# A change to a kernel

A Trainium2 kernel in raw Bass for eight cores. Each change is traced through the code before it is run; then its result is given, and at the end why.

## The inputs

From the reference program:

~~~python
kernel_name = 'mk_adaln_d1_jaxref_r8_4d2b70'
~~~

The reference program's inputs, by name, type and shape, before any split over the cores:

~~~text
L0_attn_x: float32 [8, 512, 128]
L0_attn_Wqkv: float32 [384, 128]
L0_attn_Wg: float32 [16, 128]
L0_attn_bg: float32 [16]
L0_attn_Wb: float32 [16, 128]
L0_attn_bb: float32 [16]
L0_attn_Wout: float32 [128, 128]
L0_ffn_norm1_w: float32 [128]
L0_ffn_norm2_w: float32 [128]
L0_ffn_wq: float32 [128, 128]
L0_ffn_wk: float32 [128, 128]
L0_ffn_wv: float32 [128, 128]
L0_ffn_wo: float32 [128, 128]
L0_ffn_router_w: float32 [128, 8]
L0_ffn_sh_gate: float32 [128, 256]
L0_ffn_sh_up: float32 [128, 256]
L0_ffn_sh_down: float32 [256, 128]
L0_ffn_e_gate: float32 [8, 128, 256]
L0_ffn_e_up: float32 [8, 128, 256]
L0_ffn_e_down: float32 [8, 256, 128]
L0_c: float32 [8, 128]
L0_wmod: float32 [128, 768]
~~~

## The kernel

This version passes the check below. Parts that the changes do not touch are left out, as marked.

~~~python
from contextlib import ExitStack
import concourse.bass as bass
from concourse import mybir
F32 = mybir.dt.float32
BF16 = mybir.dt.bfloat16
F32R = mybir.dt.float32r
ALU = mybir.AluOpType
ACT = mybir.ActivationFunctionType
AX = mybir.AxisListType.X
AXY = mybir.AxisListType.XY
P = 128
def adaln_block(nc, x, c, wmod, w_in, w_out, biases, w_attn, w_rout, norms, w_experts, out):
    T, D = x.shape
    H = (w_in.shape[1] - 3 * D) // 2
    DH = D // H
    NT = T // P
    E = w_rout.shape[1]
    FF = w_experts.shape[2] // 3
    NF = FF // P
    NE = E + 1
    LN_EPS, RMS_EPS, L2_EPS = 1e-5, 1e-6, 1e-12
    SCALE = float(DH) ** -0.5
    assert D == P and NT * P == T
    NSEG = P // H
    L = T // NSEG
    C = DH
    N = L // C
    R = 2 * DH
    HALF = N // 2
    WARM_START = 10
    WARM_H = 4
    WARM_SCORES = 1
    WARM_NORM = 4
    RHS_AT = 2
    DIAGONALS_AT = 5
    FACTORS_AFTER = (0, 0, 1, 1, 2, 1, 1, 2)
    assert sum(FACTORS_AFTER) == C
    NO = 4
    QPART = (0, 0, 0, 1, 1, 2)
    KPART = (0, 1, 2, 0, 1, 0)
    ROWS = DH * len(QPART)
    MROWS = 3
    NP = H // 2
    HT, TPH = T // 2, NT // 2
    NU = 2 * TPH
    PLACED = 3
    GP = 3
    GC = DH + 1
    NM = NE * NF
    LAG = 8
    NGU = 4
    FIRST_WEIGHED = (4, 7)
    WPARTS = 2
    rows_dram = nc.dram_tensor("score_rows", [2, NP - PLACED, 2, DH, len(QPART), T], BF16, kind="Internal").ap()
    comb_dram = nc.dram_tensor("combine_rows", [2, TPH * E, P], F32, kind="Internal").ap()
    top = ExitStack()
    with top:
        def sem(name):
            return top.enter_context(nc.semaphore(name))
        def sb(name, shape, dt=F32, stack=top):
            return stack.enter_context(nc.sbuf_tensor(name, shape, dt))
        psum = top.enter_context(nc.psum_tensor("psum", [P, 8, 512], F32))
        def bank(i):
            return psum[:, i, :]
# ... lines 65 to 157 left out
        with ExitStack() as gdn:
            def gb(name, shape, dt=F32):
                return sb(name, shape, dt, gdn)
# ... lines 161 to 169 left out
            PPS = sum(N * (C - j) * R for j in range(C))
# ... lines 171 to 198 left out
            TB = C * HALF * R * DH
# ... lines 200 to 204 left out
            SS, SD = (NSEG - 1) * DH * DH, (NSEG - 1) * D
# ... lines 206 to 223 left out
        def fb(name, shape, dt=F32):
            return sb(name, shape, dt, ffn)
# ... lines 226 to 241 left out
        NX = 4
# ... lines 243 to 245 left out
        after = ex[:, :, :, :].rearrange("p b k t -> p (b k t)")
        SL = max(NGU * HT, 2 * 2 * HT)
        sl = after[:, 0:NGU * HT].rearrange("p (b t) -> p b t", t=HT)
        cb = (cb_first, after[:, SL:SL + E * HT].rearrange("p (e t n) -> p e t n", e=E, n=P))
        NH = 32
        hid = fb("hid", [P, NH, HT])
# ... lines 252 to 288 left out
        s_ring = sem("ring_units")
# ... lines 290 to 293 left out
        s_rel_dve = sem("ring_released_dve")
# ... lines 295 to 297 left out
        s_ex = sem("exponentials")
        s_pv = sem("weighted_values")
        s_ct = sem("weighted_values_out")
        s_ctx = sem("context")
# ... lines 302 to 314 left out
        s_sl = sem("silu")
# ... lines 316 to 319 left out
        s_prod = sem("silu_times_up")
# ... lines 321 to 325 left out
        s_fin = sem("block_out")
        s_st = sem("stored")
        s_normw = sem("norm_weights_scaled")
        NWA, NWF = 3, 3
        turns = [(h, p) for h in range(2) for p in range(NP)]
        NW = len(turns)
        groups = []
# ... lines 333 to 338 left out
        TAIL = (("context_rows", 1, 4), ("output_projection", 3, 5), ("residual", 4, 5), ("rms", 5, 6),
# ... lines 340 to 344 left out
        LAST_SLOT = max(at for _, at, _ in TAIL)
        FIRST_TAIL = (NP + 2) * NU + 4
        def tail_at(h, slot):
            return [(kind, h, 0) for kind, *at in TAIL if at[h] == slot]
        def attention_window(w):
            steps = []
            for i in range(NU):
                steps += tail_at(0, w * NU + i - FIRST_TAIL)
                if w + 1 < PLACED and i in (0, 2):
                    steps.append(("place_q" if i == 0 else "place_k", w + 1, 0))
                if i % 2 == 0 and 0 <= w - 3 < NW:
                    steps.append(("values", w - 3, i // 2))
                    if i == 2 and w - 3 == groups[group_of[w - 3]][-1]:
                        steps.append(("weighted", group_of[w - 3], 0))
                if i % 2 == 1 and 0 <= w - 2 < NW:
                    steps.append(("shifted", w - 2, i // 2))
                if i == 2 and 0 <= w - 1 < NW:
                    steps += [("split", w - 1, 0), ("maxima", w - 1, 0)]
                    if w >= 2 and w - 2 < WPARTS * NE:
                        steps.append(("weights_low", (w - 2) // WPARTS, (w - 2) % WPARTS))
                    steps.append(("beside", w - 1, 0))
                if i == 3 and 0 <= w - 3 < NW and w - 3 == groups[group_of[w - 3]][-1]:
                    steps.append(("context", group_of[w - 3], 0))
                if i == 2 and w % WPARTS == 1 and w // WPARTS < NE:
                    steps.append(("weights_high", w // WPARTS, 0))
                if w < NW:
                    steps.append(("scores", w, i))
            return steps
        def expert_steps():
            last = NW - 1
            steps = [("values", last, 0)]
            for slot in range((NW + 2) * NU - FIRST_TAIL, LAST_SLOT + 1):
                steps += tail_at(0, slot)
            steps += [("gate_up", 0, 0), ("values", last, 1), ("weighted", len(groups) - 1, 0), ("silu", 0, 0), ("gate_up", 1, 0), ("silu", 1, 0)]
            weighed = 0
            for u in range(2 * NM + LAG):
                if 2 <= u < 2 * NM:
                    steps += [("gate_up", u, 0), ("silu", u, 0)]
                if u == 2:
                    steps.append(("context", len(groups) - 1, 0))
                steps += tail_at(1, u)
                for h in range(2):
                    late = u - h * NM - FIRST_WEIGHED[h] + 1
                    limit = min(h * NM + NF + max(2 * late, 0), (h + 1) * NM, u)
                    while h * NM <= weighed < limit:
                        if weighed % NM >= NF:
                            steps.append(("weigh", weighed, 0))
                        weighed += 1
                if u >= LAG:
                    steps.append(("down", u - LAG, 0))
                if u - LAG == NM + 1:
                    steps.append(("down_out", 0, 0))
                if u - LAG == NM + 9:
                    steps.append(("block_out", 0, 0))
            return steps + [("down_out", 1, 0), ("block_out", 1, 0)]
        order = [("place_q", 0, 0), ("place_k", 0, 0)]
        for w in range(NW + 2):
            order += attention_window(w)
        left = [step for e in range(NE) for step in [("weights_high", e, 0)] + [("weights_low", e, i) for i in range(WPARTS)] if step not in order]
        order += left
        order += expert_steps()
        readers = {"place_q": (s_rel_act, "place_q"), "place_k": (s_rel_act, "place_k"), "maxima": (s_rel_act, "maxima"),
                   "scores": (s_rel_dve, "scores"), "context": (s_rel_dve, "context"),
                   "context_rows": (s_rel_act, "context_rows"), "output_projection": (s_rel_dve, "residual"),
                   "h2_rows": (s_rel_act, "h2_rows"), "logits": (s_rel_dve, "best_logit"),
                   "combine_rows": (s_rel_dve, "combine_out"), "block_out": (s_rel_dve, "block_out")}
        second_down = ("down", NM, 0)
        ring = [u for u in order if u[0] in readers or u == second_down]
        place_of = {u: i for i, u in enumerate(ring)}
        def released(u):
            reader, kind = readers[u[0]]
            until = order.index((kind, u[1], u[2])) + 1
            kinds = [k for r, k in readers.values() if r is reader]
            return reader, sum(s[0] in kinds for s in order[:until])
        def ring_bank(u):
            return bank(place_of[u] % 3)
        def tiles(h):
            return range(h * TPH, (h + 1) * TPH)
        def half_of(h):
            return slice(h * HT, (h + 1) * HT)
        def head(g):
            return slice(64 * g, 64 * (g + 1))
        block = top.enter_context(nc.Block())
        @block.sync
        def _(sp):
# ... lines 430 to 439 left out
            def store(i, first, n, part, broadcast, ready, value):
                sp.wait_ge(ready, value)
                src = parts[PLACED * 2 * DH:P, i, part:part + 1, :] if broadcast else parts[PLACED * 2 * DH:P, i, part:part + n, :]
                if broadcast and n > 1:
                    src = src.broadcast_to([P - PLACED * 2 * DH, n, T])
                dst = rows_dram[i].rearrange("p g d r t -> (p g d) r t")
                sp.dma_start(dst[:, first:first + n, :], src).then_inc(s_stored[i], 16)
            store(0, 0, 3, 0, True, s_p1, 1)
            store(1, 5, 1, 0, True, s_p1, 2)
# ... lines 449 to 463 left out
            for h in range(2):
# ... lines 465 to 467 left out
                if h:
                    sp.wait_ge(s_pv, 2 * NW)
                spread = comb_dram[h].rearrange("(t e) n -> e t n", e=E)
                per = E // 4
# ... lines 472 to 479 left out
        def _(pool):
            done = [0]
            def link(ins):
                done[0] += 1
                ins.then_inc(s_pch, 1)
                pool.wait_ge(s_pch, done[0])
# ... lines 486 to 494 left out
            pool.wait_ge(s_const, 3 + E)
            def root(s_from, value, src, small, dst, s_to):
                n = dst.shape[1]
                pool.wait_ge(s_from, value)
                link(pool.tensor_tensor(above[:, 0:n], src, eps_wide[:, small, 0:n], ALU.add))
                pool.tensor_tensor(dst, above[:, 0:n], minus_half[:, 0:n], ALU.pow).then_inc(s_to, 1)
# ... lines 501 to 541 left out
            for i, plan in enumerate((QPART, KPART)):
                for r, part in enumerate(plan):
                    dst = place[:, i, part].rearrange("p j (g c) -> p j g c", g=2)[:, :, :, r:ROWS:len(QPART)]
                    pool.tensor_copy(dst, heads).then_inc(s_place, 1)
            for n in range(1, N):
# ... lines 547 to 555 left out
            pool.memset(mpad[:, :, :, :], 0.0).then_inc(s_place, 1)
            pool.wait_ge(s_place, 1 + GP + 2 * len(QPART))
            pool.wait_ge(s_pps, 2)
            link(pool.memset(qs[:, PLACED:NP, :], 0.0))
            link(pool.memset(ks[:, PLACED:NP, :], 1.0))
            pool.sem_inc(s_rows_set, 1)
            root(s_var2, NT, mv[:, :, 1], 0, rstd[:, :], s_rstd2)
            root(s_rms, NT, sums[:, :], 1, rstd_f[:, :], s_rmss)
            def split_maxima(w):
                pool.wait_ge(*released(("scores", w, NU - 1)))
                if w >= 2:
                    pool.wait_ge(s_ring, place_of[("maxima", w - 2, 0)] + 1)
                hi, mid, lo = (mpad[:, w % 2].rearrange("p t (g c) -> p t g c", g=2)[:, :, :, ROWS + i] for i in range(MROWS))
                m, a, b = negm[:, w % 2], mrest[:, w % 2, 0], mrest[:, w % 2, 1]
                link(pool.tensor_copy(hi, m))
                link(pool.tensor_tensor(a, m, hi, ALU.subtract))
                link(pool.tensor_copy(mid, a))
                pool.tensor_tensor(lo, a, mid, ALU.subtract).then_inc(s_mpart, 1)
            def maxima_beside(w):
                h, p = turns[w]
                pool.wait_ge(*released(("maxima", w, 0)))
                if p >= PLACED:
                    pool.wait_ge(s_spread[0], 32)
                pool.tensor_tensor(qs[:, p, half_of(h)], mrows[:, w % 2, :], qs[:, p, half_of(h)], ALU.add).then_inc(s_beside, 1)
            def weights_low(e, i):
                pool.wait_ge(s_whi, e + 1)
                piece = slice(i * 2 * FF // WPARTS, (i + 1) * 2 * FF // WPARTS)
                pool.tensor_tensor(w_lo[:, e, piece], w_raw[:, e % 2, piece], w_hi[:, e, piece], ALU.subtract).then_inc(s_wlo, 1)
            def weigh(u):
                h, e = u // NM, u % NM // NF - 1
                if u % NF == 0 and e % (E // 4) == 0:
                    pool.wait_ge(s_cld[h][e // (E // 4)], 16 * (E // 4))
                pool.wait_ge(s_prod, u + 1)
                pool.tensor_tensor(hid[:, u % NH, :], hid[:, u % NH, :], cb[h][:, e].rearrange("p t n -> p (t n)"), ALU.mult).then_inc(s_wtd[h], 1)
            for kind, a, b in order:
                if kind == "split":
# ... lines 592 to 607 left out
        def _(act):
            act.dma_start(c_col[:, :], c).then_inc(s_c, 16)
            act.dma_start(wmod_sb[:, :], wmod).then_inc(s_c, 16)
            act.wait_ge(s_c, 32)
            act.activation(c_silu[:, :], c_col[:, :], ACT.Silu).then_inc(s_silu, 1)
            act.wait_ge(s_mod, 2)
            act.activation(rows[:, :, :].rearrange("p j d -> p (j d)"), bank(0), ACT.Copy).then_inc(s_rows, 1)
# ... lines 615 to 618 left out
            for g in (0, 2):
                act.wait_ge(s_proj, g + 1)
                src = psum[0:L, 2 * g:2 * g + 2, :]
                act.activation(qkv[:, :, 2 * g:2 * g + 2, :].rearrange("p s g d -> p g s d"),
                               src[:, :, 0:3 * D].rearrange("p g (s d) -> p g s d", s=3), ACT.Copy).then_inc(s_qkv_act, 1)
                act.activation(gates[:, :, 2 * g:2 * g + 2, :].rearrange("p s g d -> p g s d"),
                               src[:, :, 3 * D:3 * D + 2 * H].rearrange("p g (s d) -> p g s d", s=2), ACT.Copy).then_inc(s_qkv_act, 1)
            act.activation(pause[:, :], scale_shift[:, 0:1], ACT.Sigmoid)
            for i in range(2):
# ... lines 628 to 640 left out
            for f in range(2):
# ... lines 642 to 644 left out
                if f == 0:
                    act.activation(sh[:, 1], src[:, 0].rearrange("p k r -> p r k"), ACT.Copy).then_inc(s_tbo, 1)
                lo = 1 - f
                act.activation(sprod[:, at + lo:at + HALF, 0:DH, :, DH], src[:, lo:, :, 0:DH].rearrange("p n k r -> p n r k"), ACT.Copy).then_inc(s_tbo, 1)
                act.wait_ge(s_pps, f + 1)
                act.activation(py[:, at:at + HALF].rearrange("p n i r -> p (n i r)"), bank(2 + f), ACT.Copy).then_inc(s_py, 1)
# ... lines 651 to 657 left out
            def by_token_out(turn, g):
                act.wait_ge(s_t1, turn + 1)
                dst = tok16[:, g // 2, :, :, 4 * (g % 2):4 * (g % 2) + 4].rearrange("t s h r -> t r (s h)")
                act.activation(dst, psum[0:L, g, :].rearrange("t (r c) -> t r c", r=4), ACT.Copy).then_inc(s_tok, 1)
# ... lines 662 to 683 left out
                act.activation(parts[:, i, 0, :], bank(3 + i), ACT.Copy).then_inc(s_p1, 1)
            for i in range(2):
                act.wait_ge(s_rest, i + 1)
                act.activation(parts[:, i, 1, :], rest[:, i, :], ACT.Copy).then_inc(s_p2, 1)
            def placed_q(p):
                u = ("place_q", p, 0)
                act.wait_ge(s_ring, place_of[u] + 1)
                act.activation(qs[:, p, :], ring_bank(u), ACT.Copy).then_inc(s_rel_act, 1)
            def placed_k(p):
                u = ("place_k", p, 0)
                act.wait_ge(s_ring, place_of[u] + 1)
                own = head(0) if p == 0 else slice(0, P)
                act.activation(ks[own, p, :], ring_bank(u)[own], ACT.Identity, bias=ones_rows[own, 0:1]).then_inc(s_rel_act, 1)
            def maxima_out(w):
                u = ("maxima", w, 0)
                act.wait_ge(s_ring, place_of[u] + 1)
                if w >= 2:
                    act.wait_ge(s_beside, w - 1)
                act.activation(mrows[:, w % 2, :], ring_bank(u)[:, 0:HT], ACT.Copy).then_inc(s_rel_act, 1)
            def exponentials(n):
                act.wait_ge(s_x2, n + 1)
                if n >= NX:
                    act.wait_ge(s_pv, n - NX + 1)
                act.activation(ex[:, n % NX], psum[:, 3 + 2 * (n % 2):5 + 2 * (n % 2), :], ACT.Exp, scale=SCALE).then_inc(s_ex, 1)
            def weighted(g):
                if g == len(groups) - 1:
                    act.activation(pause[:, :], eps_wide[:, 0, 0:1], ACT.Silu)
                act.wait_ge(s_pv, 2 * groups[g][-1] + 2)
                if g >= 2:
                    act.wait_ge(s_ring, place_of[("context", g - 2, 0)] + 1)
                act.activation(ct[:, g % 2, :], bank(7)[:, 0:HT], ACT.Copy).then_inc(s_ct, 1)
            def weights_high(e):
                act.wait_ge(s_we[e % 2], 16 * (e // 2 + 1))
                act.activation(w_hi[:, e, :], w_raw[:, e % 2, :], ACT.Copy).then_inc(s_whi, 1)
            def context_rows_out(h):
                u = ("context_rows", h, 0)
                act.wait_ge(s_ring, place_of[u] + 1)
                act.activation(ctxT[:, half_of(h)], ring_bank(u)[:, 0:HT], ACT.Copy).then_inc(s_rel_act, 1)
            def squares(h):
                for tt in tiles(h):
                    act.wait_ge(s_x3, tt + 1)
                    act.activation(t512[:, tt, :], x3[:, tt, :], ACT.Square, accum_out=sums[:, tt:tt + 1]).then_inc(s_rms2, 1)
            def h2_rows_out(h):
                u = ("h2_rows", h, 0)
                act.wait_ge(s_ring, place_of[u] + 1)
                act.activation(h2T[:, half_of(h)], ring_bank(u)[:, 0:HT], ACT.Copy, scale=norm_w[:, 1:2]).then_inc(s_rel_act, 1)
                act.wait_ge(*released(u))
                act.activation(h2_hi[:, half_of(h)], h2T[:, half_of(h)], ACT.Copy).then_inc(s_h2hi, 1)
            def silu(u):
                act.wait_ge(s_gu, u + 1)
                act.activation(sl[:, u % NGU, :], bank(3 + u % NGU)[:, 0:HT], ACT.Silu).then_inc(s_sl, 1)
            for kind, a, b in order:
                if kind == "place_q":
                    placed_q(a)
                elif kind == "place_k":
                    placed_k(a)
                elif kind == "maxima":
                    maxima_out(a)
                elif kind == "shifted":
                    exponentials(2 * a + b)
                elif kind == "weighted":
                    weighted(a)
                elif kind == "weights_high":
                    weights_high(a)
# ... lines 748 to 753 left out
                elif kind == "logits_tanh":
                    act.wait_ge(s_lgm, a + 1)
                    act.activation(th[:, 0], lg_less[:, :], ACT.Tanh, scale=0.5).then_inc(s_lge, 1)
                elif kind == "difference_tanh":
                    act.wait_ge(s_dd, a + 1)
                    act.activation(r1[:, 5, :], r1[:, 4, :], ACT.Tanh, scale=0.5).then_inc(s_de, 1)
                elif kind == "silu":
                    silu(a)
                elif kind == "down_out":
                    act.wait_ge(s_dn, (a + 1) * NM)
                    src = ring_bank(second_down) if a else bank(7)
                    act.activation(dT[:, half_of(a)], src[:, 0:HT], ACT.Copy, scale=gb_col[:, 0:1]).then_inc(s_dT, 1)
        @block.vector
        def _(dve):
            count = [0]
            def link(ins):
                count[0] += 1
                ins.then_inc(s_vch, 1)
                dve.wait_ge(s_vch, count[0])
# ... lines 773 to 805 left out
            for g in (1, 3):
                dve.wait_ge(s_proj, g + 1)
                src = psum[0:L, 2 * g:2 * g + 2, :]
                dve.tensor_copy(qkv[:, :, 2 * g:2 * g + 2, :].rearrange("p s g d -> p g s d"),
                                src[:, :, 0:3 * D].rearrange("p g (s d) -> p g s d", s=3)).then_inc(s_qkv_dve, 1)
                dve.tensor_copy(gates[:, :, 2 * g:2 * g + 2, :].rearrange("p s g d -> p g s d"),
                                src[:, :, 3 * D:3 * D + 2 * H].rearrange("p g (s d) -> p g s d", s=2)).then_inc(s_qkv_dve, 1)
            for i in range(2):
                dve.wait_ge(s_sq, i + 1)
# ... lines 815 to 821 left out
            def decay(k):
                link(dve.tensor_tensor(flat[:, :, k * C:C * C:C + 1], flat[:, :, (k - 1) * C:(C - 1) * C:C + 1], a[:, :, k:C], ALU.mult))
# ... lines 824 to 864 left out
            for n in range(1, N):
                if n in (1, HALF):
                    dve.wait_ge(s_tbo, 2 if n == 1 else 3)
                link(dve.tensor_tensor(sprod[:, n, :, :, 0:DH], sh[:, n].unsqueeze(2).broadcast_to([P, R, DH, DH]),
                                       transfer[n // HALF][:, n % HALF, :, DH:R].unsqueeze(1).broadcast_to([P, R, DH, DH]), ALU.mult))
# ... lines 870 to 888 left out
            def row_of(j):
                return rows[:, j, :].unsqueeze(1).broadcast_to([P, NT, D])
# ... lines 891 to 918 left out
            def values_out(j):
                for tt in range(NT):
                    pairs = v_ext[:, tt].rearrange("p (j g) c -> p j g c", g=2)[:, j:NP:GP, :, GC * j:GC * j + DH]
                    dve.tensor_copy(pairs, bank(5).rearrange("p (t j g d) -> p t j g d", t=NT, g=2, d=DH)[:, tt, j:NP:GP]).then_inc(s_v, 1)
            dve.wait_ge(s_place, 1 + GP + 2 * len(QPART))
            dve.wait_ge(s_vp, 1)
            for j in range(GP - 1):
                values_out(j)
            u = ("place_k", 0, 0)
            dve.wait_ge(s_ring, place_of[u] + 1)
            dve.tensor_scalar(ks[head(1), 0, :], ring_bank(u)[head(1)], ones_rows[head(1), 0:1], None, ALU.add).then_inc(s_k0, 1)
            values_out(GP - 1)
            def row_maximum(w, i):
                u = ("scores", w, i)
                dve.wait_ge(s_ring, place_of[u] + 1)
                if i == 0 and w >= 2:
                    dve.wait_ge(s_mpart, w - 1)
                dve.tensor_reduce(negm[:, w % 2, i // 2, i % 2:i % 2 + 1], ring_bank(u), AX, ALU.max, negate=True).then_inc(s_rel_dve, 1)
            def context(g):
                u = ("context", g, 0)
                h, first = turns[groups[g][0]]
                n = 2 * len(groups[g])
                dve.wait_ge(s_ring, place_of[u] + 1)
                got = ring_bank(u)[:, 0:TPH * 2 * GP * GC].rearrange("p (t h c) -> p t h c", t=TPH, c=GC)[:, :, 0:n]
                link(dve.reciprocal(rc[:, :, 0:n], got[:, :, :, DH]))
                mine = ctx[:, h * TPH:(h + 1) * TPH, 2 * first * DH:(2 * first + n) * DH]
                link(dve.tensor_tensor(mine.rearrange("p t (h d) -> p t h d", d=DH),
                                       got[:, :, :, 0:DH], rc[:, :, 0:n].unsqueeze(3).broadcast_to([P, TPH, n, DH]), ALU.mult))
                dve.sem_inc(s_rel_dve, 1)
                dve.sem_inc(s_ctx, 1)
            def residual(h):
                u = ("output_projection", h, 0)
                dve.wait_ge(s_ring, place_of[u] + 1)
                for tt in tiles(h):
                    at = tt % TPH * D
                    dve.tensor_tensor(x3[:, tt, :], xf[:, tt, :], ring_bank(u)[:, at:at + D], ALU.add).then_inc(s_x3, 1)
                dve.wait_ge(s_x3, (h + 1) * TPH)
                dve.sem_inc(s_rel_dve, 1)
            def rms_scale(h):
                dve.wait_ge(s_rms2s, h + 1)
                for tt in tiles(h):
                    dve.tensor_scalar(xr[:, tt, :], x3[:, tt, :], rstd_f[:, tt:tt + 1], None, ALU.mult).then_inc(s_xr2, 1)
            def h2_rest(h):
                dve.wait_ge(s_h2hi, h + 1)
                dve.tensor_tensor(h2_lo[:, half_of(h)], h2T[:, half_of(h)], h2_hi[:, half_of(h)], ALU.subtract).then_inc(s_h2lo, 1)
            def wide(i):
                return r1[:, i, :].unsqueeze(2).broadcast_to([P, TPH, E])
            def first_of(pick):
                link(dve.tensor_reduce(r1[:, 1, :], pick, AX, ALU.max))
                link(dve.tensor_tensor(pick, pick, wide(1), ALU.is_equal))
            def best_logit(h):
                u = ("logits", h, 0)
                dve.wait_ge(s_ring, place_of[u] + 1)
                lg = ring_bank(u)[:, 0:TPH * E].rearrange("p (t e) -> p t e", t=TPH)
                link(dve.tensor_reduce(r1[:, 1, :], lg, AX, ALU.max))
                link(dve.tensor_tensor(less, lg, wide(1), ALU.subtract))
                dve.sem_inc(s_rel_dve, 1)
            def find_first():
                link(dve.scalar_tensor_tensor(rt[:, 2], less, 0.0, rank[:, :, :], ALU.is_ge, ALU.mult))
                first_of(rt[:, 2])
            def second_logit():
                link(dve.scalar_tensor_tensor(rt[:, 3], rt[:, 2], -3e38, less, ALU.mult, ALU.add))
                link(dve.tensor_reduce(second, rt[:, 3], AX, ALU.max))
                dve.sem_inc(s_lgm, 1)
            def find_second():
                link(dve.tensor_tensor(rt[:, 4], rt[:, 3], second.unsqueeze(2).broadcast_to([P, TPH, E]), ALU.is_equal))
                link(dve.tensor_tensor(rt[:, 4], rt[:, 4], rank[:, :, :], ALU.mult))
            def halves():
                link(dve.tensor_tensor(rt[:, 0], rt[:, 2], rt[:, 4], ALU.add))
                link(dve.tensor_tensor(rt[:, 1], rt[:, 4], rt[:, 2], ALU.subtract))
                link(dve.tensor_scalar(rt[:, 0], rt[:, 0], 0.5, None, ALU.mult))
            def exponents(h):
                dve.wait_ge(s_lge, h + 1)
                link(dve.tensor_scalar(th[:, 1], th[:, 0], -1.0, 1.0, ALU.mult, ALU.add))
                link(dve.reciprocal(th[:, 1], th[:, 1]))
                link(dve.scalar_tensor_tensor(th[:, 2], th[:, 0], 1.0, th[:, 1], ALU.add, ALU.mult))
            def difference():
                link(dve.tensor_reduce(r1[:, 2, :], th[:, 2, 0:TPH * E].rearrange("p (t e) -> p t e", e=E), AX, ALU.add))
                link(dve.reciprocal(r1[:, 2, :], r1[:, 2, :]))
                link(dve.scalar_tensor_tensor(r1[:, 4, :], th[:, 2, TPH * E:], 1.0, r1[:, 2, :], ALU.subtract, ALU.mult))
                dve.sem_inc(s_dd, 1)
            def combine(h):
                dve.wait_ge(s_de, h + 1)
                link(dve.scalar_tensor_tensor(rt[:, 1], rt[:, 1], 0.5, wide(5), ALU.mult, ALU.mult))
                link(dve.tensor_tensor(comb[:, :, :], rt[:, 0], rt[:, 1], ALU.add))
                dve.sem_inc(s_cm, 1)
            def combine_out(h):
                u = ("combine_rows", h, 0)
                dve.wait_ge(s_ring, place_of[u] + 1)
                if h:
                    dve.wait_ge(s_cst, 16)
                link(dve.tensor_copy(combT[:, :], ring_bank(u)[0:TPH * E, 0:P]))
                dve.sem_inc(s_rel_dve, 1)
                dve.sem_inc(s_cmT, 1)
            def product(u):
                dve.wait_ge(s_sl, u + 1)
                if u >= NH:
                    dve.wait_ge(s_dn, u - NH + 1)
                dve.tensor_tensor(hid[:, u % NH, :], bank(3 + u % NGU)[:, HT:2 * HT], sl[:, u % NGU, :], ALU.mult).then_inc(s_prod, 1)
            def weigh(u):
                h, e = u // NM, u % NM // NF - 1
                if u % NF == 0 and e % (E // 4) == 0:
                    dve.wait_ge(s_cld[h][e // (E // 4)], 16 * (E // 4))
                dve.wait_ge(s_prod, u + 1)
                dve.tensor_tensor(hid[:, u % NH, :], hid[:, u % NH, :], cb[h][:, e].rearrange("p t n -> p (t n)"), ALU.mult).then_inc(s_wtd[h], 1)
            def block_out(h):
                u = ("block_out", h, 0)
                dve.wait_ge(s_y0, h + 1)
                dve.wait_ge(s_ring, place_of[u] + 1)
                for tt in tiles(h):
                    at = tt % TPH * P
                    dve.tensor_tensor(x_tok[:, tt, :], x_tok[:, tt, :], ring_bank(u)[:, at:at + P], ALU.add).then_inc(s_fin, 1)
            for kind, a, b in order:
                if kind == "scores":
                    row_maximum(a, b)
                elif kind == "context":
                    context(a)
                elif kind == "residual":
                    residual(a)
# ... lines 1038 to 1055 left out
                elif kind == "difference":
                    difference()
                elif kind == "combine":
                    combine(a)
                elif kind == "combine_out":
                    combine_out(a)
                elif kind == "silu":
                    product(a)
                elif kind == "weigh" and a >= NM:
                    weigh(a)
                elif kind == "block_out":
                    block_out(a)
        @block.tensor
        def _(pe):
            def keep_warm(n, dst, rhs):
                for _ in range(n):
                    pe.matmul(dst, ident[:, :], rhs, start=True, stop=True)
# ... lines 1073 to 1075 left out
            pe.wait_ge(s_silu, 1)
            for i, j in enumerate((0, 1, 5)):
                last = pe.matmul(bank(1)[:, i:i + 1], wmod_sb[:, j * D:(j + 1) * D], c_silu[:, 0:1], start=(i == 0), stop=True, skip_group_check=True)
            last.then_inc(s_mod, 1)
# ... lines 1080 to 1095 left out
            def lanes_of(b, comp):
                for d in range(DH):
                    src = qkv[:, comp].rearrange("p s (h d) -> p d (s h)", d=DH)[:, d, :]
                    last = pe.transpose(bank(b)[:, d * L:(d + 1) * L], src, ident[0:L, 0:L])
                last.then_inc(s_lanes, 1)
# ... lines 1101 to 1106 left out
            def decay_diagonals():
                pe.wait_ge(s_gdiag, 1)
                pe.wait_ge(s_kn, 1)
                pe.wait_ge(s_qraw, 1)
                for f in range(2):
                    pe.matmul(bank(f), ident[:, :], gdiag[:, f * HALF:(f + 1) * HALF].rearrange("p n k r -> p (n k r)"), start=True, stop=False, skip_group_check=True)
# ... lines 1113 to 1118 left out
            def transfer_term(i):
                for f in range(2):
                    pe.wait_ge(s_tb, 2 * i + f + 1)
                    last = pe.matmul(bank(f), ident[:, :], tb[:, f, i].rearrange("p n k r -> p (n k r)"), start=False, stop=(i == C - 1), skip_group_check=True)
                    if i == C - 1:
                        last.then_inc(s_tbs, 1)
            def output_factor(f, j):
                half = slice(f * HALF, (f + 1) * HALF)
                dst = bank(2 + f).rearrange("p (n i r) -> p n i r", n=HALF, r=R)
                pe.wait_ge(s_pp, j + 1)
                pe.matmul(dst[:, :, j:C, :], ident[:, :], pp[j][:, half], start=(j == 0), stop=False, skip_group_check=True)
                if j == C - 1:
                    pe.wait_ge(s_qg, 1)
                    pe.matmul(dst[:, :, :, DH:R], ident[:, :], qg[:, half], start=False, stop=True, skip_group_check=True).then_inc(s_pps, 1)
# ... lines 1133 to 1139 left out
            def own_outputs(f):
                own = py[:, f * HALF:(f + 1) * HALF].rearrange("p n i r -> p (n i) r")
                pe.wait_ge(s_py, f + 1)
                if f == 0:
                    pe.wait_ge(s_amc, 1)
                dst = bank(4 + f).rearrange("p (t r) -> p t r", r=R)
                pe.matmul(dst[:, :, 0:DH], ident[:, :], own[:, :, 0:DH], start=True, stop=False, skip_group_check=True)
                if f == 0:
                    pe.matmul(dst[:, 0:C, DH:R], ident[:, :], own[:, 0:C, DH:R], start=False, stop=False, skip_group_check=True)
            def outputs(n):
                f, at = n // HALF, n % HALF * C
                dst = bank(4 + f).rearrange("p (t r) -> p t r", r=R)[:, at:at + C, :]
                pe.wait_ge(s_op, n)
                for k in range(DH):
                    last = pe.matmul(dst, ident[:, :], oprod[:, n % NO, k], start=False, stop=(k == DH - 1), skip_group_check=True)
                last.then_inc(s_ops_step, 1)
# ... lines 1156 to 1195 left out
            def by_token(b, lhsT, rhs, n=D):
                for tt in range(NT):
                    last = pe.matmul(bank(b)[:, tt * n:(tt + 1) * n], lhsT[:, tt * P:(tt + 1) * P], rhs, start=(tt == 0), stop=True, skip_group_check=True)
                return last
# ... lines 1200 to 1213 left out
            by_token(5, hTf, w_attn_sb[:, 2, :]).then_inc(s_vp, 1)
            def take(u):
                i = place_of[u]
                if i >= 3:
                    pe.wait_ge(*released(ring[i - 3]))
                return ring_bank(u)
            def placement(kind, p):
                i = 0 if kind == "place_q" else 1
                dst = take((kind, p, 0))
                pe.wait_ge(s_p3[i], 1)
                pe.wait_ge(s_place, 1 + GP + 2 * len(QPART))
                for part in range(3):
                    last = pe.matmul(dst, place[:, i, part, p, :], parts[:, i, part, :], start=(part == 0), stop=(part == 2))
                last.then_inc(s_ring, 1)
            def scores(w, i):
                h, p = turns[w]
# ... lines 1230 to 1240 left out
                tt, g = h * TPH + i // 2, i % 2
                pe.matmul(dst, qs[head(g), p, tt * P:(tt + 1) * P], ks[head(g), p, :], start=True, stop=True, tile_position=(64 * g, 0)).then_inc(s_ring, 1)
            def maxima(w):
                dst = take(("maxima", w, 0))
                pe.wait_ge(s_mpart, w + 1)
                for tt in range(TPH):
                    last = pe.matmul(dst[:, tt * P:(tt + 1) * P], mpad[:, w % 2, tt, :], ident_bf[:, :], start=(tt == 0), stop=True, skip_group_check=True)
                last.then_inc(s_ring, 1)
            def shifted(w, j):
                h, p = turns[w]
# ... lines 1251 to 1253 left out
                if n >= 2:
                    pe.wait_ge(s_ex, n - 1)
                elif n == 0:
                    pe.wait_ge(s_v, GP * NT)
# ... lines 1258 to 1263 left out
                last.then_inc(s_x2, 1)
            def values(w, j):
                p = turns[w][1]
                n, g_turns = 2 * w + j, groups[group_of[w]]
                first, final = n == 2 * g_turns[0], n == 2 * g_turns[-1] + 1
                pe.wait_ge(s_ex, n + 1)
                if first and group_of[w]:
                    pe.wait_ge(s_ct, group_of[w])
# ... lines 1272 to 1277 left out
            def contexts(g):
                dst = take(("context", g, 0))
                pe.wait_ge(s_ct, g + 1)
                n = 2 * GP * GC
                for tt in range(TPH):
                    last = pe.matmul(dst[:, tt * n:(tt + 1) * n], ct[:, g % 2, tt * P:(tt + 1) * P], gather[:, :, :, :].rearrange("p j g c -> p (j g c)"),
                                     start=(tt == 0), stop=True, skip_group_check=True)
                last.then_inc(s_ring, 1)
            def transposed(u, src, h):
                dst = take(u)
                for i, tt in enumerate(tiles(h)):
                    last = pe.transpose(dst[:, i * P:(i + 1) * P], src[:, tt, :], ident[:, :])
                last.then_inc(s_ring, 1)
            def projected(u, lhsT, rhs, h, n):
                dst = take(u)
                for i, tt in enumerate(tiles(h)):
                    last = pe.matmul(dst[:, i * n:(i + 1) * n], lhsT[:, tt * P:(tt + 1) * P], rhs, start=(i == 0), stop=True, skip_group_check=True)
                last.then_inc(s_ring, 1)
            def exactly(dst, w, rhs_hi, rhs_lo, start, stop):
                e, columns = w
                pe.matmul(dst, w_hi[:, e, columns], rhs_hi, start=start, stop=False, skip_group_check=True)
                pe.matmul(dst, w_lo[:, e, columns], rhs_hi, start=False, stop=False, skip_group_check=True)
                return pe.matmul(dst, w_hi[:, e, columns], rhs_lo, start=False, stop=stop, skip_group_check=True)
            def weights(u, which):
                at = which * FF + u % NF * P
                return u % NM // NF, slice(at, at + P)
            def gate_up(u):
                h = u // NM
                if u % NM == 0:
                    pe.wait_ge(s_h2lo, h + 1)
                if u < NM and u % NF == 0:
                    pe.wait_ge(s_wlo, WPARTS * (u // NF + 1))
                if u >= NGU:
                    pe.wait_ge(s_prod, u - NGU + 1)
                else:
                    pe.wait_ge(s_ex, 2 * NW - 1 + u // 2)
                dst = bank(3 + u % NGU)
                exactly(dst[:, 0:HT], weights(u, 0), h2_hi[:, half_of(h)], h2_lo[:, half_of(h)], True, True)
                exactly(dst[:, HT:2 * HT], weights(u, 1), h2_hi[:, half_of(h)], h2_lo[:, half_of(h)], True, True).then_inc(s_gu, 1)
            def down(u):
                if u == 0:
                    pe.wait_ge(s_ct, len(groups))
                    pe.wait_ge(s_wd, 16)
                dst = take(second_down) if u == NM else ring_bank(second_down) if u > NM else bank(7)
                if u % NM < NF:
                    pe.wait_ge(s_prod, u + 1)
                else:
                    pe.wait_ge(s_wtd[u // NM], u % NM - NF + 1)
                at = u % NF * P
                pe.matmul(dst[:, 0:HT], w_down[:, u % NM // NF, at:at + P], hid[:, u % NH, :], start=(u % NM == 0), stop=(u % NM == NM - 1), skip_group_check=True).then_inc(s_dn, 1)
                if u == NM:
                    pe.sem_inc(s_ring, 1)
            for kind, a, b in order:
                u = (kind, a, b)
                if kind in ("place_q", "place_k"):
                    placement(kind, a)
                elif kind == "scores":
                    scores(a, b)
                elif kind == "maxima":
                    maxima(a)
                elif kind == "shifted":
                    shifted(a, b)
                elif kind == "values":
                    values(a, b)
                elif kind == "context":
                    contexts(a)
                elif kind == "context_rows":
# ... lines 1345 to 1352 left out
                elif kind == "logits":
                    pe.wait_ge(*released(("h2_rows", a, 0)))
                    projected(u, h2T, w_rout_sb[:, :], a, E)
                elif kind == "combine_rows":
                    pe.wait_ge(s_cm, a + 1)
                    pe.transpose(take(u)[0:TPH * E, 0:P], comb[:, :, :].rearrange("p t e -> p (t e)"), ident[:, :]).then_inc(s_ring, 1)
                elif kind == "gate_up":
                    gate_up(a)
                elif kind == "down":
                    down(a)
                elif kind == "block_out":
                    pe.wait_ge(s_dT, a + 1)
                    dst = take(u)
                    for i, tt in enumerate(tiles(a)):
                        last = pe.transpose(dst[:, i * P:(i + 1) * P], dT[:, tt * P:(tt + 1) * P], ident[:, :])
                    last.then_inc(s_ring, 1)
NCORES = 8
def build(nc, shapes):
    args = [nc.dram_tensor(name, shape, F32, kind="ExternalInput").ap() for name, shape in shapes]
    out = nc.dram_tensor("out", shapes[0][1], F32, kind="ExternalOutput").ap()
    adaln_block(nc, *args, out)
def kernel(L0_attn_x, L0_attn_Wqkv, L0_attn_Wg, L0_attn_bg, L0_attn_Wb, L0_attn_bb, L0_attn_Wout,
# ... lines 1375 to 1379 left out
    def arr(a):
        return np.ascontiguousarray(a)
    x = arr(L0_attn_x)
    D = x.shape[2]
    H = L0_attn_Wg.shape[0]
    w_in = arr(np.concatenate([arr(L0_attn_Wqkv), arr(L0_attn_Wg), arr(L0_attn_Wb)], axis=0).T)
    biases = arr(np.tile(np.stack([arr(L0_attn_bg), arr(L0_attn_bb)], axis=1), (P // H, 1)))
# ... lines 1387 to 1403 left out
~~~

## The check

Each version is built for the chip and then run in the instruction-level simulator with its race detector on. The run must end, and the outputs must be finite and agree with the reference within bounds. A version can fail by a data race, a semaphore race, a deadlock, NaN or inf, wrong values, a read of memory that it has not written, or a refusal by the build. The simulator fills memory that was never written with NaN and refuses most reads of bytes that still belong to an earlier tile.

## Change 1, to the kernel above

~~~diff
--- before.py
+++ after.py
@@ -49,6 +49,7 @@
     NM = NE * NF
     LAG = 8
     NGU = 4
+    EARLY = 2
     FIRST_WEIGHED = (4, 7)
     WPARTS = 2
     rows_dram = nc.dram_tensor("score_rows", [2, NP - PLACED, 2, DH, len(QPART), T], BF16, kind="Internal").ap()
@@ -369,13 +370,15 @@
                     steps.append(("weights_high", w // WPARTS, 0))
                 if w < NW:
                     steps.append(("scores", w, i))
+                if w == NW + 1 and 0 < i <= EARLY:
+                    steps.append(("early_gate_up", i - 1, 0))
             return steps
         def expert_steps():
             last = NW - 1
             steps = [("values", last, 0)]
             for slot in range((NW + 2) * NU - FIRST_TAIL, LAST_SLOT + 1):
                 steps += tail_at(0, slot)
-            steps += [("gate_up", 0, 0), ("values", last, 1), ("weighted", len(groups) - 1, 0), ("silu", 0, 0), ("gate_up", 1, 0), ("silu", 1, 0)]
+            steps += [("values", last, 1), ("weighted", len(groups) - 1, 0), ("early_silu", 0, 0), ("early_silu", 1, 0)]
             weighed = 0
             for u in range(2 * NM + LAG):
                 if 2 <= u < 2 * NM:
@@ -407,10 +410,11 @@
                    "scores": (s_rel_dve, "scores"), "context": (s_rel_dve, "context"),
                    "context_rows": (s_rel_act, "context_rows"), "output_projection": (s_rel_dve, "residual"),
                    "h2_rows": (s_rel_act, "h2_rows"), "logits": (s_rel_dve, "best_logit"),
-                   "combine_rows": (s_rel_dve, "combine_out"), "block_out": (s_rel_dve, "block_out")}
+                   "combine_rows": (s_rel_dve, "combine_out"), "early_gate_up": (s_rel_dve, "early_silu"), "block_out": (s_rel_dve, "block_out")}
         second_down = ("down", NM, 0)
         ring = [u for u in order if u[0] in readers or u == second_down]
         place_of = {u: i for i, u in enumerate(ring)}
+        nth_of = {u: sum(v[0] != "early_gate_up" for v in ring[:i + 1]) for i, u in enumerate(ring)}
         def released(u):
             reader, kind = readers[u[0]]
             until = order.index((kind, u[1], u[2])) + 1
@@ -564,7 +568,7 @@
             def split_maxima(w):
                 pool.wait_ge(*released(("scores", w, NU - 1)))
                 if w >= 2:
-                    pool.wait_ge(s_ring, place_of[("maxima", w - 2, 0)] + 1)
+                    pool.wait_ge(s_ring, nth_of[("maxima", w - 2, 0)])
                 hi, mid, lo = (mpad[:, w % 2].rearrange("p t (g c) -> p t g c", g=2)[:, :, :, ROWS + i] for i in range(MROWS))
                 m, a, b = negm[:, w % 2], mrest[:, w % 2, 0], mrest[:, w % 2, 1]
                 link(pool.tensor_copy(hi, m))
@@ -687,16 +691,16 @@
                 act.activation(parts[:, i, 1, :], rest[:, i, :], ACT.Copy).then_inc(s_p2, 1)
             def placed_q(p):
                 u = ("place_q", p, 0)
-                act.wait_ge(s_ring, place_of[u] + 1)
+                act.wait_ge(s_ring, nth_of[u])
                 act.activation(qs[:, p, :], ring_bank(u), ACT.Copy).then_inc(s_rel_act, 1)
             def placed_k(p):
                 u = ("place_k", p, 0)
-                act.wait_ge(s_ring, place_of[u] + 1)
+                act.wait_ge(s_ring, nth_of[u])
                 own = head(0) if p == 0 else slice(0, P)
                 act.activation(ks[own, p, :], ring_bank(u)[own], ACT.Identity, bias=ones_rows[own, 0:1]).then_inc(s_rel_act, 1)
             def maxima_out(w):
                 u = ("maxima", w, 0)
-                act.wait_ge(s_ring, place_of[u] + 1)
+                act.wait_ge(s_ring, nth_of[u])
                 if w >= 2:
                     act.wait_ge(s_beside, w - 1)
                 act.activation(mrows[:, w % 2, :], ring_bank(u)[:, 0:HT], ACT.Copy).then_inc(s_rel_act, 1)
@@ -710,14 +714,14 @@
                     act.activation(pause[:, :], eps_wide[:, 0, 0:1], ACT.Silu)
                 act.wait_ge(s_pv, 2 * groups[g][-1] + 2)
                 if g >= 2:
-                    act.wait_ge(s_ring, place_of[("context", g - 2, 0)] + 1)
+                    act.wait_ge(s_ring, nth_of[("context", g - 2, 0)])
                 act.activation(ct[:, g % 2, :], bank(7)[:, 0:HT], ACT.Copy).then_inc(s_ct, 1)
             def weights_high(e):
                 act.wait_ge(s_we[e % 2], 16 * (e // 2 + 1))
                 act.activation(w_hi[:, e, :], w_raw[:, e % 2, :], ACT.Copy).then_inc(s_whi, 1)
             def context_rows_out(h):
                 u = ("context_rows", h, 0)
-                act.wait_ge(s_ring, place_of[u] + 1)
+                act.wait_ge(s_ring, nth_of[u])
                 act.activation(ctxT[:, half_of(h)], ring_bank(u)[:, 0:HT], ACT.Copy).then_inc(s_rel_act, 1)
             def squares(h):
                 for tt in tiles(h):
@@ -725,13 +729,13 @@
                     act.activation(t512[:, tt, :], x3[:, tt, :], ACT.Square, accum_out=sums[:, tt:tt + 1]).then_inc(s_rms2, 1)
             def h2_rows_out(h):
                 u = ("h2_rows", h, 0)
-                act.wait_ge(s_ring, place_of[u] + 1)
+                act.wait_ge(s_ring, nth_of[u])
                 act.activation(h2T[:, half_of(h)], ring_bank(u)[:, 0:HT], ACT.Copy, scale=norm_w[:, 1:2]).then_inc(s_rel_act, 1)
                 act.wait_ge(*released(u))
                 act.activation(h2_hi[:, half_of(h)], h2T[:, half_of(h)], ACT.Copy).then_inc(s_h2hi, 1)
-            def silu(u):
+            def silu(u, src):
                 act.wait_ge(s_gu, u + 1)
-                act.activation(sl[:, u % NGU, :], bank(3 + u % NGU)[:, 0:HT], ACT.Silu).then_inc(s_sl, 1)
+                act.activation(sl[:, u % NGU, :], src[:, 0:HT], ACT.Silu).then_inc(s_sl, 1)
             for kind, a, b in order:
                 if kind == "place_q":
                     placed_q(a)
@@ -757,8 +761,10 @@
                 elif kind == "difference_tanh":
                     act.wait_ge(s_dd, a + 1)
                     act.activation(r1[:, 5, :], r1[:, 4, :], ACT.Tanh, scale=0.5).then_inc(s_de, 1)
+                elif kind == "early_silu":
+                    silu(a, ring_bank(("early_gate_up", a, 0)))
                 elif kind == "silu":
-                    silu(a)
+                    silu(a, bank(3 + a % NGU))
                 elif kind == "down_out":
                     act.wait_ge(s_dn, (a + 1) * NM)
                     src = ring_bank(second_down) if a else bank(7)
@@ -925,12 +931,12 @@
             for j in range(GP - 1):
                 values_out(j)
             u = ("place_k", 0, 0)
-            dve.wait_ge(s_ring, place_of[u] + 1)
+            dve.wait_ge(s_ring, nth_of[u])
             dve.tensor_scalar(ks[head(1), 0, :], ring_bank(u)[head(1)], ones_rows[head(1), 0:1], None, ALU.add).then_inc(s_k0, 1)
             values_out(GP - 1)
             def row_maximum(w, i):
                 u = ("scores", w, i)
-                dve.wait_ge(s_ring, place_of[u] + 1)
+                dve.wait_ge(s_ring, nth_of[u])
                 if i == 0 and w >= 2:
                     dve.wait_ge(s_mpart, w - 1)
                 dve.tensor_reduce(negm[:, w % 2, i // 2, i % 2:i % 2 + 1], ring_bank(u), AX, ALU.max, negate=True).then_inc(s_rel_dve, 1)
@@ -938,7 +944,7 @@
                 u = ("context", g, 0)
                 h, first = turns[groups[g][0]]
                 n = 2 * len(groups[g])
-                dve.wait_ge(s_ring, place_of[u] + 1)
+                dve.wait_ge(s_ring, nth_of[u])
                 got = ring_bank(u)[:, 0:TPH * 2 * GP * GC].rearrange("p (t h c) -> p t h c", t=TPH, c=GC)[:, :, 0:n]
                 link(dve.reciprocal(rc[:, :, 0:n], got[:, :, :, DH]))
                 mine = ctx[:, h * TPH:(h + 1) * TPH, 2 * first * DH:(2 * first + n) * DH]
@@ -948,7 +954,7 @@
                 dve.sem_inc(s_ctx, 1)
             def residual(h):
                 u = ("output_projection", h, 0)
-                dve.wait_ge(s_ring, place_of[u] + 1)
+                dve.wait_ge(s_ring, nth_of[u])
                 for tt in tiles(h):
                     at = tt % TPH * D
                     dve.tensor_tensor(x3[:, tt, :], xf[:, tt, :], ring_bank(u)[:, at:at + D], ALU.add).then_inc(s_x3, 1)
@@ -968,7 +974,7 @@
                 link(dve.tensor_tensor(pick, pick, wide(1), ALU.is_equal))
             def best_logit(h):
                 u = ("logits", h, 0)
-                dve.wait_ge(s_ring, place_of[u] + 1)
+                dve.wait_ge(s_ring, nth_of[u])
                 lg = ring_bank(u)[:, 0:TPH * E].rearrange("p (t e) -> p t e", t=TPH)
                 link(dve.tensor_reduce(r1[:, 1, :], lg, AX, ALU.max))
                 link(dve.tensor_tensor(less, lg, wide(1), ALU.subtract))
@@ -1004,17 +1010,17 @@
                 dve.sem_inc(s_cm, 1)
             def combine_out(h):
                 u = ("combine_rows", h, 0)
-                dve.wait_ge(s_ring, place_of[u] + 1)
+                dve.wait_ge(s_ring, nth_of[u])
                 if h:
                     dve.wait_ge(s_cst, 16)
                 link(dve.tensor_copy(combT[:, :], ring_bank(u)[0:TPH * E, 0:P]))
                 dve.sem_inc(s_rel_dve, 1)
                 dve.sem_inc(s_cmT, 1)
-            def product(u):
+            def product(u, src):
                 dve.wait_ge(s_sl, u + 1)
                 if u >= NH:
                     dve.wait_ge(s_dn, u - NH + 1)
-                dve.tensor_tensor(hid[:, u % NH, :], bank(3 + u % NGU)[:, HT:2 * HT], sl[:, u % NGU, :], ALU.mult).then_inc(s_prod, 1)
+                dve.tensor_tensor(hid[:, u % NH, :], src[:, HT:2 * HT], sl[:, u % NGU, :], ALU.mult).then_inc(s_prod, 1)
             def weigh(u):
                 h, e = u // NM, u % NM // NF - 1
                 if u % NF == 0 and e % (E // 4) == 0:
@@ -1024,7 +1030,7 @@
             def block_out(h):
                 u = ("block_out", h, 0)
                 dve.wait_ge(s_y0, h + 1)
-                dve.wait_ge(s_ring, place_of[u] + 1)
+                dve.wait_ge(s_ring, nth_of[u])
                 for tt in tiles(h):
                     at = tt % TPH * P
                     dve.tensor_tensor(x_tok[:, tt, :], x_tok[:, tt, :], ring_bank(u)[:, at:at + P], ALU.add).then_inc(s_fin, 1)
@@ -1059,8 +1065,12 @@
                     combine(a)
                 elif kind == "combine_out":
                     combine_out(a)
+                elif kind == "early_silu":
+                    product(a, ring_bank(("early_gate_up", a, 0)))
+                    dve.wait_ge(s_prod, a + 1)
+                    dve.sem_inc(s_rel_dve, 1)
                 elif kind == "silu":
-                    product(a)
+                    product(a, bank(3 + a % NGU))
                 elif kind == "weigh" and a >= NM:
                     weigh(a)
                 elif kind == "block_out":
@@ -1301,7 +1311,7 @@
             def weights(u, which):
                 at = which * FF + u % NF * P
                 return u % NM // NF, slice(at, at + P)
-            def gate_up(u):
+            def gate_up(u, dst):
                 h = u // NM
                 if u % NM == 0:
                     pe.wait_ge(s_h2lo, h + 1)
@@ -1309,9 +1319,8 @@
                     pe.wait_ge(s_wlo, WPARTS * (u // NF + 1))
                 if u >= NGU:
                     pe.wait_ge(s_prod, u - NGU + 1)
-                else:
-                    pe.wait_ge(s_ex, 2 * NW - 1 + u // 2)
-                dst = bank(3 + u % NGU)
+                if EARLY <= u < EARLY + NGU:
+                    pe.wait_ge(s_ex, 2 * NW - 1 + u % NGU // 2)
                 exactly(dst[:, 0:HT], weights(u, 0), h2_hi[:, half_of(h)], h2_lo[:, half_of(h)], True, True)
                 exactly(dst[:, HT:2 * HT], weights(u, 1), h2_hi[:, half_of(h)], h2_lo[:, half_of(h)], True, True).then_inc(s_gu, 1)
             def down(u):
@@ -1356,8 +1365,10 @@
                 elif kind == "combine_rows":
                     pe.wait_ge(s_cm, a + 1)
                     pe.transpose(take(u)[0:TPH * E, 0:P], comb[:, :, :].rearrange("p t e -> p (t e)"), ident[:, :]).then_inc(s_ring, 1)
+                elif kind == "early_gate_up":
+                    gate_up(a, take(u))
                 elif kind == "gate_up":
-                    gate_up(a)
+                    gate_up(a, bank(3 + a % NGU))
                 elif kind == "down":
                     down(a)
                 elif kind == "block_out":
~~~

### Trace

1. Hunks in order.
 - `EARLY = 2`: a constant.
 - `attention_window`: in window `w == NW + 1` it appends ("early_gate_up", 0, 0) at i=1 and ("early_gate_up", 1, 0) at i=2.
 - `expert_steps`: drops gate_up/silu 0 and 1 and puts early_silu 0 and 1 after "weighted".
 - `readers`: early_gate_up joins the three-bank ring, released through `s_rel_dve`. `nth_of` counts ring entries without early ones.
 - Pool, ACT and DVE `s_ring` waits move from `place_of + 1` to `nth_of`.
 - `silu` and `product` take a source bank. DVE adds a wait on `s_prod` and a `sem_inc(s_rel_dve)`.
 - `gate_up` takes `dst`; its `s_ex` wait moves to u in 2..5.
 - PE dispatches early_gate_up with `take(u)`.

2. Sizes. A bank holds 512 fp32, and a place_q output fills one with T columns. T=512 fits this, giving NT=4, TPH=2, NU=4, HT=256. With D=128 and 64 rows per head, DH=8 gives ROWS=48, H=16, NP=8, NW=16. These values are inferred; `FACTORS_AFTER` sums to 8, which agrees with C=8. The last window is w=17.

3. Does `nth_of` match the real `s_ring` count? Every ring producer increments `s_ring` once: placement, scores, maxima, contexts, transposed, projected, combine_rows, block_out, and second_down by `pe.sem_inc(s_ring, 1)`. An early gate_up ends in `.then_inc(s_gu, 1)` only. For an entry ahead of the early pair, `nth_of` equals `place_of + 1`, so place_q 0 waits for 1 as before. For the next context after the pair, at place p, the old formula would ask p+1 while only p-1 increments exist by then. `nth_of` sums non-early entries of `ring[:p+1]`, which is p-1. For the final block_out both sides are again smaller by two. The counts agree.

4. Do the banks follow? `ring_bank` and `take` still use `place_of`, so early entries consume slots. Groups of three pairs give an order near the end of scores(15,3), maxima(15), a context of the group ending at turn 13, half 0's combine_rows, early 0, early 1, the last context. The group builder is left out, so the exact neighbours are not certain. On that order early 0 waits for maxima(15), early 1 for the earlier context, the last context for half 0's combine_rows, and half 1's context_rows for early 0. Each reader step stands earlier in `order` than the PE step that waits for it, early_silu 0 included: it precedes `tail_at(1, 4)`. No cycle appears here.

5. Does the release of an early bank cover both readers? ACT runs `act.activation(sl[...], src[:, 0:HT], ACT.Silu).then_inc(s_sl, 1)`. DVE's `product` waits `s_sl >= u + 1`, then reads `src[:, HT:2*HT]` and increments `s_prod`. Could the bare `sem_inc` fire before that read ends? The Trainium skill (PSUM) warns that a sequencer-only increment may fire while an engine instruction is in flight. `dve.wait_ge(s_prod, a + 1)` stands between them, and `s_prod` is raised by product alone, so value 1 means product 0 completed. ACT's read completed before it through `s_sl`. Both accesses are ordered before the release, and ACT and DVE are never in that bank together.

6. Does `released` count these increments properly? Its `kinds` list for `s_rel_dve` now holds scores, context, residual, best_logit, combine_out, early_silu and block_out. DVE walks the same `order` and increments once per such step except block_out, early_silu included. Later values rise by one and then two on both sides. `released(("early_gate_up", 0, 0))` looks up ("early_silu", 0, 0), which `expert_steps` appends. `order.index` finds it, so no lookup fails. second_down has no `readers` entry, so it must never be `ring[i-3]`: after it come only block_out 0 and 1, as before.

7. Removed `s_ex` waits. Formerly u=0,1 wrote banks 3 and 4, read by exponentials n=30, hence `s_ex >= 31`. They now write the ring, ordered by step 4. For u=2: `2 * NW - 1 + 2 % 4 // 2` = 32, bank 5, last read by exponential 31. For u=3: 32, bank 6. For u=4: 31, bank 3, last read by n=30. For u=5: 31, bank 4. For u=6, bank 5: `s_prod >= 3`, which is product 2 done. For u=4 the `s_prod >= 1` wait also frees `sl[:, 0]`. Each fixed bank's first expert write is guarded.

8. Is `sl` still safe against `ex`, which it aliases? `sl` covers `after[:, 0:1024]`, which is `ex[:, 0]`, last filled by exponential 28 and read by values n=28. ACT reaches early_silu after `weighted(last)`, which waits `s_pv >= 2 * 15 + 2` = 32. All values matmuls are complete by then, so neither silu overwrites live weights.

9. Do the early matmuls read ready operands? `gate_up(0)` keeps `pe.wait_ge(s_h2lo, 1)`. `h2_rest` waits `s_h2hi`, so `h2_hi` and `h2_lo` of half 0 are both written. `s_wlo >= 2` covers both parts of expert 0: `weights_low(0, 0)` and `(0, 1)` come in windows 2 and 3, and each waits `s_whi >= 1`. If NF were 1, u=1 would wait for 4, whose steps come in windows 4 and 5. The earlier position crosses no weight write.

10. Could PE stop at `s_h2lo` for ever? That would follow if half 0's h2_rows came later than PE's early step. Window 17 at i=1 is tail slot 17*4 + 1 - 44 = 25. Printed entries put context_rows at 1, output_projection at 3, residual at 4, rms at 5. The remaining TAIL entries are left out, and the tail loop in `expert_steps` allows slots from 28 on. h2_rows follows on rms in dataflow, ahead of logits and the combine chain, so slot 25 leaves twenty slots. Nothing printed puts it past 25, but the number is not shown.

11. PE neighbours in window 17: shifted(15,0) before early 0, values(14,1) before early 1, shifted(15,1) after it. values writes bank 7, and shifted's outputs are read in banks 3 to 6; the ring is 0 to 2. ACT's exponential 31 needs `s_pv >= 28`, from values steps already issued, so no loop arises. Parts of scores, shifted and values are left out.

12. Accumulation inside an early bank: the left half's three matmuls finish before the right half's `start=True`. The Trainium skill (PSUM) says this clears bits and not data, so the left sum stays. Any earlier data in the ring bank is overwritten by the starts.

13. Order of `s_gu` and `s_prod`: PE issues units 0, 1, then 2 onward; ACT and DVE take early_silu 0, 1, then silu 2 onward. Each u+1 still means its own unit. `hid[:, 0]` and `hid[:, 1]` are written before down(0) and down(1), which wait `s_prod`. `silu`, `product` and `gate_up` are called with both arguments at every printed site.

14. Weighing: no fault follows from the printed lines. The riskiest new access is the reuse of an early gate_up's ring bank by half 1's tail, closed by `dve.wait_ge(s_prod, a + 1)` before `dve.sem_inc(s_rel_dve, 1)`. What remains is the unprinted slot of h2_rows, where a deadlock would begin. The forecast is that the version passes.

Verdict before the run: it passes the check (chance of passing: 88 in 100).

### Result

The version passed the check. It also gave the right result on a Trainium2 chip.

## Why change 1 passed

A near version failed with a semaphore race:

~~~text
SemaphoreRace: PE (I-2644) increments semaphore 192:ring_units from 96 to 97 and is not ordered after DVE (I-1489)'s wait for it >= 95, which can be met by PE (I-2619) (incremented it to 95) and also by this update: on hardware the wait may pass after either.
~~~

From that version to this one (the hunks that bear on the fault; 10 others are left out):

~~~diff
--- before.py
+++ after.py
@@ -415,4 +415,5 @@
         ring = [u for u in order if u[0] in readers or u == second_down]
         place_of = {u: i for i, u in enumerate(ring)}
+        nth_of = {u: sum(v[0] != "early_gate_up" for v in ring[:i + 1]) for i, u in enumerate(ring)}
         def released(u):
             reader, kind = readers[u[0]]
@@ -944,5 +945,5 @@
                 h, first = turns[groups[g][0]]
                 n = 2 * len(groups[g])
-                dve.wait_ge(s_ring, place_of[u] + 1)
+                dve.wait_ge(s_ring, nth_of[u])
                 got = ring_bank(u)[:, 0:TPH * 2 * GP * GC].rearrange("p (t h c) -> p t h c", t=TPH, c=GC)[:, :, 0:n]
                 link(dve.reciprocal(rc[:, :, 0:n], got[:, :, :, DH]))
@@ -1367,5 +1368,4 @@
                 elif kind == "early_gate_up":
                     gate_up(a, take(u))
-                    pe.sem_inc(s_ring, 1)
                 elif kind == "gate_up":
                     gate_up(a, bank(3 + a % NGU))
~~~

The easiest place to break was the `s_ring` count once the early pair entered the ring. In this version an early `gate_up` signals only `s_gu`, attached to its last matmul. `nth_of` leaves the pair out of every printed `s_ring` wait, while `place_of` still selects banks.

The near version kept `place_of[u] + 1` and added `pe.sem_inc(s_ring, 1)` after `gate_up(a, take(u))`. The message says that the step from 96 to 97 (I-2644) can also meet DVE's wait for 95 (I-1489), besides I-2619. I-2644 is one of those bare increments: an increment attached to a matmul cannot land ahead of an earlier one, and the only other bare increment of `s_ring` on PE, under `if u == NM`, stands unchanged in the version that passed. In the near version each ring entry raises `s_ring` once, so the step to 97 belongs to place 96. There `take(u)` makes PE wait only for the reader of `ring[93]`, whose count is 94, so it does not order the increment after the wait for 95. I-1489 is likely the wait in `context`; the message does not name it. The deciding rule is the Trainium skill's (PSUM): a sequencer-only increment waits for earlier instructions to be dispatched, not completed. It may therefore pass the matmul whose completion supplies an earlier count. Matmul increments come in program order.

The passing kernel keeps one such line, under `if u == NM`. There `pe.wait_ge(s_prod, u + 1)` precedes it. That wait needs product NM on DVE, and through `s_sl` silu NM on ACT. ACT's silu NM comes after that engine's earlier `s_ring` waits; DVE's wait in `combine_out` for half 1 comes after product NM, and what covers it is the wait on `s_prod` in the `gate_up` that PE issues just before this `down`.

The trace in hindsight. The forecast was right. Step 3 decided it: it found that early units raise only `s_gu` and that `nth_of` matches the remaining `s_ring` increments. Step 5 cited the skill's rule about bare increments, for DVE's release, where the `s_prod` wait closes it; the trace did not apply it to a PE increment of `s_ring`. One sentence is too broad: step 9 says that the earlier position crosses no weight write. With step 2's sizes and `NE` above 7, the weight steps in `left` stand in `order` after the early pair and before the place where `gate_up` 0 and 1 stood. They write slices of later experts, which units 0 and 1 do not read, and `gate_up` waits on `s_wlo` for its own expert, so the conclusion holds. Recounted: p-1 in step 3, `s_ex` values 32, 32, 31, 31 in step 7, `s_pv` 32 and 28 in steps 8 and 11, slot 25 in step 10. Steps 4 and 10 rested on left-out lines, the group builder and the TAIL entries; step 2's sizes were inferred. The pass settles step 10's doubt: no deadlock at `s_h2lo`.

To carry over. When a new user joins a shared PSUM ring, check that each counted increment sits on the producing matmul or, if it is a bare `sem_inc`, is ordered after each wait that does not count it or after the increments which that wait counts, and that waits count only the entries that increment while bank choice counts all of them.
